# A change to a kernel

A Trainium2 kernel in raw Bass. Each change is traced through the code before it is run; then its result is given, and at the end why.

## The inputs

From the reference program:

~~~python
kernel_name = 'mk_flamingo_gated_d4_seqx_r4_8a89f1'
~~~

The reference program's inputs, by name, type and shape:

~~~text
x: float32 [8, 256, 256]
ctx_768: float32 [8, 256, 192]
mask_BxS_bk0: bool [8, 256]
g_xattn: float32 [4]
g_ffn: float32 [4]
L0_xattn_Wv: float32 [128, 256]
L0_xattn_bv: float32 [128]
L0_xattn_Wt: float32 [128, 192]
L0_xattn_bt: float32 [128]
L0_ffn_router_w: float32 [8, 256]
L0_ffn_router_b: float32 [8]
L0_ffn_w1: float32 [8, 256, 1024]
L0_ffn_b1: float32 [8, 1024]
L0_ffn_w2: float32 [8, 1024, 256]
L0_ffn_b2: float32 [8, 256]
L0_ffn_gamma: float32 [256]
L0_ffn_beta: float32 [256]
L1_xattn_Wq: float32 [256, 256]
L1_xattn_Wkv: float32 [512, 192]
L1_ffn_Wg: float32 [8, 256]
L1_ffn_W1: float32 [8, 682, 256]
L1_ffn_W2: float32 [8, 682, 256]
L1_ffn_W3: float32 [8, 256, 682]
L2_xattn_w_q: float32 [256, 1024]
L2_xattn_w_k: float32 [192, 1024]
L2_xattn_w_v: float32 [192, 1024]
L2_xattn_w_o: float32 [1024, 256]
L2_xattn_b_o: float32 [256]
L2_ffn_gate_w: float32 [8, 256]
L2_ffn_gate_bias: float32 [8]
L2_ffn_w1: float32 [8, 256, 256]
L2_ffn_w3: float32 [8, 256, 256]
L2_ffn_w2: float32 [8, 256, 256]
L2_ffn_sw1: float32 [512, 256]
L2_ffn_sw3: float32 [512, 256]
L2_ffn_sw2: float32 [256, 512]
L3_xattn_Wq: float32 [256, 256]
L3_xattn_bq: float32 [256]
L3_xattn_Wk: float32 [192, 256]
L3_xattn_bk: float32 [256]
L3_xattn_Wv: float32 [192, 256]
L3_xattn_bv: float32 [256]
L3_xattn_Wo: float32 [256, 256]
L3_xattn_bo: float32 [256]
L3_ffn_g_info: float32 [12, 2, 256]
L3_ffn_W_qkv: float32 [256, 768]
L3_ffn_W_proj: float32 [256, 256]
L3_ffn_b_proj: float32 [256]
~~~

## The kernel

This version passes the check below. Parts that the changes do not touch are left out, as marked.

~~~python
import math
from collections import defaultdict
from contextlib import ExitStack
import concourse.bass as bass
from concourse import mybir
F32 = mybir.dt.float32
U8 = mybir.dt.uint8
I32 = mybir.dt.int32
F32R = mybir.dt.float32r
ALU = mybir.AluOpType
ACT = mybir.ActivationFunctionType
AXX = mybir.AxisListType.X
RMAX = bass.bass_isa.ReduceOp.max
P = 128
B, S, D = 8, 256, 256
T = S // P
NT = B * T
DC = D // P
CTX, CK = 192, 96
# ... lines 20 to 23 left out
ROWS = 256
# ... lines 25 to 28 left out
BLOCKS = 8 * XROWS // ROWS + 16
F1T = -(-F1 // P)
F2 = 256
NE = 8
# ... lines 33 to 38 left out
FRONT = 5
# ... lines 40 to 54 left out
class Packed:
    def __init__(self, name, qscale, mask=False, bias=False, clip=False, proj=False, own=False):
# ... lines 57 to 61 left out
        self.base = defaultdict(int)
# ... lines 63 to 73 left out
        self.total = {"ct": 16 * B * ctx, "cs": 2 * B * ctx, "xs": 2 * B, "ws": 6, "qs": 2 * B, "ks": 2 * B,
# ... lines 75 to 78 left out
        for b in range(ROOMS):
            self.total[f"mp{b}"] = self.total[f"mf{b}"] = self.used[b]
# ... lines 81 to 84 left out
L3X = Packed("l3x", 0.25, bias=True, clip=True, proj=True)
L3F = Packed("l3f", 0.25, proj=True, own=True)
class Mix:
    def __init__(self, name, f, ring, cuts, slots, shared):
        self.name, self.f, self.ring, self.cuts, self.slots, self.shared = name, f, ring, cuts, slots, shared
        self.ft = -(-f // P)
        self.up = expert_size(f) - self.ft * D
        self.parts = len(cuts)
        self.first = NBLK if shared else 0
        self.jobs = [tuple(range(shared))] * self.first + [(shared + k,) for k in range(NE + DYN)]
        self.sets = shared + NE + DYN
        self.tiles = [[(w, h) for w in job for h in range(self.ft)] for job in self.jobs]
# ... lines 97 to 110 stand in the diff
        for q in range(ring):
            for part in range(self.parts):
                self.total[f"w{q + ring * part}"] = 16 * len(range(q, self.sets, ring))
            self.total[f"wd{q}"] = 16 * len(range(q, self.sets, ring))
    def columns(self, part):
# ... lines 116 to 118 left out
    def loaded(self, w, part):
        q = f"w{w % self.ring + self.ring * part}"
        return q, self.base[q] + 16 * (w // self.ring + 1)
    def down_loaded(self, w):
        q = f"wd{w % self.ring}"
        return q, self.base[q] + 16 * (w // self.ring + 1)
    def rows_in(self, k):
        q, n = f"xg{(k - self.first) % 4}", (k - self.first) // 4
        return q, self.base[q] + 16 * (n + 1)
# ... lines 128 to 131 left out
L1F = Mix("l1f", F1, 2, (1536, 2816), 14, 0)
L2F = Mix("l2f", F2, 5, (1024,), 14, 2)
def steps(eng, step, chain=None, links=0):
    step(0, 0, True, False)
    with eng.Fori(0, B // 2 - 1) as j:
        if chain:
            chain.loop(j, 2 * links)
        for b in range(2):
            step(j * 2 + 1 + b, 1 - b, False, False)
    if chain:
        chain.leave(B // 2 - 1)
    step(B - 1, 1, False, True)
class Chain:
    def __init__(self, eng, sem, base=0):
        self.eng, self.sem, self.base, self.k, self.total = eng, sem, base, 0, base
    def loop(self, i, per):
        self.total = self.base = self.total + self.k
        self.base = self.total + i * per
        self.k, self.per = 0, per
    def leave(self, n):
        assert self.k == self.per, f"{self.sem}: {self.k} increments in the body, {self.per} said"
        self.total += n * self.per
        self.base, self.k = self.total, 0
    def link(self, ins):
        self.k += 1
        ins.then_inc(self.sem, 1)
        self.eng.wait_ge(self.sem, self.base + self.k)
def build(nc, a, out, layers=8):
    ctx = ExitStack()
    with ctx:
        def sb(name, shape, dt=F32):
            return ctx.enter_context(nc.sbuf_tensor(name, shape, dt))
        def under(name, shape, dt=F32):
            with nc.sbuf_tensor(name, shape, dt) as t:
# ... lines 166 to 179 left out
        w13 = under("w13", [P, 3072])
# ... lines 181 to 183 left out
        raw1 = w13[:, 0:1536].rearrange("p (w c f) -> p w c f", w=3, c=DC)
        raw = {"l1x": raw1, "l3x": raw1, "l3f": w3f[:, :].rearrange("p (w c f) -> p w c f", w=3, c=DC)}
        wq, wk, wv = {}, {}, {}
        wo = {s.name: sb(f"wo_{s.name}", [P, DC, D]) for s in (L3X, L3F)}
        bo = {s.name: sb(f"bo_{s.name}", [P, D]) for s in (L2X, L3X, L3F)}
# ... lines 189 to 192 left out
        wqs = sb("wqs", [P, DC, D]); qg = sb("qg", [P, D])
        EW = expert_size(F1)
        with ExitStack() as packed:
            def lay(name, shape, dt=F32R):
                return packed.enter_context(nc.sbuf_tensor(name, shape, dt))
# ... lines 198 to 203 stand in the diff
            kpack = [lay(f"kpack{b}", [P, 8, S]) for b in range(3)]
            pT16 = [lay(f"pT16_{k}", [P, T * S], F32) for k in range(8)]
            xT16 = lay("xT16", [P, 2, DC, S])
            cT16 = lay("cT16", [CK, 2, 2, S])
            qf = lay("qf", [P, 2, S], F32)
# ... lines 209 to 252 left out
        ARENA = 16 * S + T * NH * 64 + (3 + 8) * 512 + 8 * S
        arena = under("arena", [P, ARENA])
# ... lines 255 to 260 left out
        def cut(n):
            o[0] += n
            return arena[:, o[0] - n:o[0]]
# ... lines 264 to 270 left out
        on = [sb(f"on{t}", [P, D]) for t in range(T)]
        xt2 = arena[:, ARENA - DC * S:ARENA].rearrange("p (c s) -> p c s", c=DC)
        xtb = [xt, xt2]
        guided = 1200
        sq = [arena[:, guided + k * 512:guided + (k + 1) * 512] for k in range(2)]
        gprod = arena[:, guided + 1024:guided + 1536]
        ssq, ssg, inv, inv2 = (arena[:, guided + 2048 + k * NT * NH:guided + 2048 + (k + 1) * NT * NH] for k in range(4))
        hid0 = arena[:, 0:F0 // P * S].rearrange("p (c s) -> p c s", s=S)
        class Room:
            pass
        rooms = {}
        for s in (L1F, L2F):
            r = rooms[s.name] = Room()
            o[0] = 0
            r.all = cut(NT * D).rearrange("p (t d) -> p t d", d=D)
            r.hid = [cut(ROWS) for _ in range(s.slots)]
            n = o[0]
            r.xt = [[split[:, n + k * 1024 + w * 512:n + k * 1024 + w * 512 + 512].rearrange("p (c s) -> p c s", c=DC)
                     for w in range(2)] for k in range(2)]
            o[0] += 2048
# ... lines 291 to 297 stand in the diff
        tmp = scr[:, 0:D]
        z = scr[:, D:2 * D]
        nmax = sb("nmax", [P, NH + 1, T])
        esum = sb("esum", [P, NH, T])
        rec = sb("rec", [P, NH])
        recs = sb("recs", [P, T, NH])
        idle = sb("idle", [P, 3])
# ... lines 305 to 310 left out
        gw = sb("gw", [P, 2, NT])
        slf = sb("slf", [P, 2, NT])
        sli = sb("sli", [P, 2, NT], I32)
# ... lines 314 to 318 left out
        lg = sb("lg", [P, NT, NE]); sel = sb("sel", [P, NT, NE]); gm = sb("gm", [P, NT])
# ... lines 320 to 329 left out
        names = ("x_in", "w0_in", "w0f_in", "att_in", "consts", "tanh", "phase", "out_done", "w3_in", "w2a_in", "w2b_in",
                 "xn", "xnT", "xt", "rq", "rd", "zero")
        g = {n: sem(n) for n in names}
        def group(p, *ns):
            return {n: sem(f"{p}_{n}") for n in ns}
        ph = {"l2x": group("l2x", "ct", "q", "k", "v", "qc", "kc", "vc", "s", "mx", "e", "pT", "pTc", "pv", "oc", "dve",
# ... lines 336 to 342 stand in the diff
        sm = group("sim", "q", "sq", "qc", "prod", "sums", "sqrt", "dve", "pool")
        pk = group("pk", *L1X.total, "dve", "mr", "mc", "qi", "bv", "bp")
        for s in (L1X, L3X, L3F):
            ph[s.name] = pk
        for s, then in ((L1X, L3X), (L3X, L3F)):
            then.base.update((n, s.base[n] + s.total[n]) for n in s.total)
        table = nc.dram_tensor("rows_by_expert", (BLOCKS, ROWS, D), F32, kind="Internal").ap()
# ... lines 350 to 354 left out
        packs = {s.name: s for s in (L1X, L3X, L3F)}
        asked, requests = {}, 0
        for n, one in (("l0x", 1 + B), ("l0f", 1 + B), ("l1x", B), ("l1f", 1), ("l2x", B), ("l2f", 1), ("l3x", B),
                       ("sim", 2)):
# ... lines 359 to 362 left out
        mixes = {s.name: s for s in (L1F, L2F)}
# ... lines 364 to 368 left out
        def _(sp):
            sp.dma_start(x[:, :, :], a["x"].rearrange("b (t p) d -> p (b t) d", p=P)).then_inc(g["x_in"], 16)
            for dst, src in ((w0v[:, :, :], a["w0v"]), (w0t[:, :, :], a["w0t"]), (b0v[:, :], a["b0v"]),
                             (b0t[:, :], a["b0t"]), (gates_x[:, :], a["g_xattn"].partition_broadcast(P)),
                             (gates_f[:, :], a["g_ffn"].partition_broadcast(P))):
                sp.dma_start(dst, src).then_inc(g["w0_in"], 16)
            def contexts(name, sem_in, sem_used, per):
# ... lines 376 to 378 left out
                with sp.Fori(1, B) as n:
# ... lines 380 to 382 left out
            def load_set(s, w, src, free_up=None, free_down=None):
                n = w - s.shared
# ... lines 385 to 388 left out
                else:
                    sp.wait_ge(mo["dy"], s.base["dy"] + 1)
                    e = sp.value_load(dyni[0:1, 0, n - NE:n - NE + 1], min_val=0, max_val=NE - 1)
                    src = src[bass.ds(e, 1), :, :].rearrange("o p w -> (o p) w")
                if free_up:
                    sp.wait_ge(mo["a"], free_up)
                for part in range(s.parts):
                    sp.dma_start(weights(ew, s, w, part), src[:, s.columns(part)]).then_inc(mo[s.loaded(w, part)[0]], 16)
                if free_down:
                    sp.wait_ge(mo["y"], free_down)
                sp.dma_start(set_of(ew, s, w)[:, s.up:], src[:, s.up:]).then_inc(mo[s.down_loaded(w)[0]], 16)
            def first_experts(s, src):
                sp.wait_ge(g["phase"], n_phase[s.name] - 1 - (1 if s.shared else 0))
                for w in range(s.ring):
                    load_set(s, w, src)
            def experts(s, src):
                m, r, at = mo, rooms[s.name], s.base
                def block(k):
# ... lines 407 to 409 left out
                    return bass.ds(sp.value_load(dyni[0:1, 1, e - NE:e - NE + 1], min_val=0, max_val=BLOCKS - 1), 1)
                def rows_for(k):
                    e = k - s.first
                    if e == 0:
                        sp.wait_ge(m["sc"], at["sc"] + 16 * 2 * NT)
                    if e == NE:
                        sp.wait_ge(m["dy"], at["dy"] + 1)
                    if e >= 4:
                        sp.wait_ge(m["tp"], at["tp"] + k - 3)
                    sp.dma_start(r.rows[e % 4], table[block(k), :, :].rearrange("o (t p) d -> p (o t) d", p=P))\
                        .then_inc(m[f"xg{e % 4}"], 16)
                if not s.shared:
                    for k in range(3):
                        rows_for(k)
                for k, job in enumerate(s.jobs):
# ... lines 425 to 431 left out
                    if e >= 0:
                        to = block(k)
                        sp.wait_ge(m["yo"], at["yo"] + k + 1)
                        sp.dma_start(table[to, :, :].rearrange("o (t p) d -> p (o t) d", p=P), r.y[e % 4])\
                            .then_inc(m[f"ys{e % 4}"], 16)
            def packing(s):
                m, at = pk, s.base
# ... lines 439 to 461 left out
                for n in range(-3, B):
                    ahead = 0 <= n + 2 < B
                    if ahead:
                        if n >= 1:
                            sp.wait_ge(m["st"], at["st"] + n * NH)
                        if n == -2:
                            sp.wait_ge(m["ones"], at["ones"] + s.total["ones"])
# ... lines 469 to 491 left out
            if "l1f" in run:
                first_experts(L1F, a["we1"])
                experts(L1F, a["we1"])
            if "l2f" in run:
                first_experts(L2F, a["we2"])
            if "l2x" in run:
                contexts("l2x", ph["l2x"]["ct"], ph["l2x"]["v"], L2X.vjobs)
            if "l2f" in run:
                experts(L2F, a["we2"])
            if "l3x" in run:
                packing(L3X)
# ... lines 503 to 508 left out
        def _(pool):
# ... lines 510 to 521 left out
            def select(t, fill, base, pattern, cm, op=ALU.not_equal):
                pool.wait_ge(g["consts"], done[0])
                nc.gpsimd.affine_select(out=t, in_=t, compare_op=op, fill=fill, base=base,
# ... lines 525 to 558 left out
            later = [(raw["l3x"][0:r, w, :, :], a[f"{v}_l3x"]) for w, (v, r) in enumerate((("wq", P), ("wk", CK), ("wv", CK)))]
            loads += [(bo["l2x"][:, :], a["bo_l2x"].partition_broadcast(P))]
            loads += [(raw["l3f"][:, w, :, :], a[f"{v}_l3f"]) for w, v in enumerate(("wq", "wk", "wv"))]
            for s in (L3X, L3F):
# ... lines 563 to 567 left out
            for dst, src in loads:
                pool.dma_start(dst, src).then_inc(g["att_in"], 16)
# ... lines 570 to 573 left out
            def split_packed(s):
                at = s.base["ws"]
                for w, r in enumerate((P, s.kdim, s.kdim)):
                    high = w16[s.name][w][0]
                    nc.gpsimd.tensor_copy(high[0:r, :, :], raw[s.name][0:r, w, :, :]).then_inc(pk["ws"], 1)
                pool.wait_ge(pk["ws"], at + 3)
                for w, r in enumerate((P, s.kdim, s.kdim)):
                    high, low = w16[s.name][w]
                    nc.gpsimd.tensor_tensor(low[0:r, :, :], raw[s.name][0:r, w, :, :], high[0:r, :, :], ALU.subtract)\
                        .then_inc(pk["ws"], 1)
# ... lines 584 to 589 stand in the diff
                if s is L3X:
                    nc.gpsimd.memset(qx[:, :].bitcast(F32), 0.0).then_inc(m["qi"], 1)
                    pool.wait_ge(m["qi"], 1)
                    for j in range(2):
                        rows = qx[64 * j + 32:64 * j + 64, :].rearrange("p (r c) -> p r c", c=NX + 2)[:, :, 0:NX]
                        rows = rows.rearrange("p r (g k) -> p r g k", k=NH)[:, :, :, j]
                        nc.gpsimd.affine_select(out=rows, in_=rows, compare_op=ALU.not_equal, fill=1.0, base=-17,
                                                pattern=[[0, 8], [0, NREG]], channel_multiplier=1).then_inc(m["qi"], 1)
                        pool.wait_ge(m["qi"], 2 + j)
                def parts(dst, src, done, k):
                    nc.gpsimd.tensor_copy(dst[:, 0, :, :], src).then_inc(m[done], 1)
                    pool.wait_ge(m[done], at[done] + 2 * k + 1)
                    nc.gpsimd.tensor_tensor(dst[:, 1, :, :], src, dst[:, 0, :, :], ALU.subtract).then_inc(m[done], 1)
                def made(what, n):
                    b, k = s.place[what, n]
                    pool.wait_ge(m[f"mp{b}"], at[f"mp{b}"] + k + 1)
                def filled(what, n):
                    b, k = s.place[what, n]
# ... lines 608 to 624 left out
                    nc.gpsimd.tensor_scalar(w, w, math.exp(EXP_HIGH), math.exp(EXP_LOW), ALU.min, ALU.max)\
                        .then_inc(m["cl"], 1)
                if not s.own:
                    root({"asked": asked[s.name]}, 1, rstd[:, :], rstd[:, :], mhalf[:, 0:T])
                if s.proj:
# ... lines 630 to 635 stand in the diff
                        if s.clip and 0 <= n < B and by_pool(h + 1) > by_pool(h):
                            clamp(n, h)
                        if h == 4 and ahead:
                            filled("xT", n + 3)
                            parts(xT16, xt[:, :, :], "xs", n + 3)
# ... lines 641 to 654 left out
            def mixture(s):
                m, r, at = mo, rooms[s.name], s.base
# ... lines 657 to 665 left out
                all_rows = table.rearrange("b s d -> (b s) d")
# ... lines 667 to 672 left out
                pool.wait_ge(m["sl"], at["sl"] + 1)
                for t in range(NT):
                    for w in range(2):
                        nc.gpsimd.indirect_dma_start(
                            all_rows, bass.IndirectOffsetOnAxis(ap=sli[:, w, t:t + 1], axis=0), r.all[:, t, :], None)\
                            .then_inc(m["sc"], 16)
                for w in range(s.ring, s.sets):
                    split_set(w)
                if s.shared:
                    pool.wait_ge(g["w3_in"], 16 * 3)
                    split_packed(L3X)
                    split_packed(L3F)
                if not s.shared:
                    for sem_, jobs, pairs in (("w2b_in", 22, later2[2:4]), ("w2a_in", 23, later2[0:2])):
                        pool.wait_ge(m["a"], at["a"] + s.a0[jobs])
                        for dst, src in pairs:
# ... lines 689 to 702 stand in the diff
                    with pool.Fori(0, B) as n:
                        root(l0x, n + 2, norms[:, :], norms[:, :], mhalf[:, 0:2 * T])
                elif name == "l0f":
                    root(l0f, 1, rstda[:, :], rstda[:, :], mhalf[:, 0:NT])
                    if "l1x" in run:
                        pool.wait_ge(g["att_in"], 16 * g["n_loads"])
                        split_packed(L1X)
                    with pool.Fori(0, B) as n:
# ... lines 711 to 720 left out
                else:
                    m = ph[name]
                    def normalise(n, ahead):
                        for h in range(NH):
                            pool.wait_ge(m["e"], n * NH + h + 1)
                            nc.gpsimd.tensor_tensor(esum[:, h, :], esum[:, h, :], minus1[:, 0:T], ALU.pow)\
                                .then_inc(m["psum"], 1)
                            pool.wait_ge(m["psum"], n * NH + h + 1)
                            p3 = prob[h % 3].rearrange("p (t k) -> p t k", t=T)
                            nc.gpsimd.tensor_tensor(p3, p3, esum[:, h, :].rearrange("p (t o) -> p t o", o=1)
# ... lines 731 to 740 stand in the diff
            stt, ts, tt = V.scalar_tensor_tensor, V.tensor_scalar, V.tensor_tensor
            def root(m, k, ins):
                ins.then_inc(g["rq"], 1)
                dve.wait_ge(g["rd"], m["asked"] + k)
            def stats(ch, m, k, srcs):
# ... lines 746 to 748 left out
                V.memset(idle[:, 0:1], 0.0)
# ... lines 750 to 753 left out
            LN = 2
# ... lines 755 to 758 left out
            def all_stats(ch, m, first=B - 1):
# ... lines 760 to 762 left out
                V.memset(idle[:, 0:1], 0.0)
# ... lines 764 to 767 left out
            def normalise(n, b):
                for t in range(T):
                    r = bass.ds(n * T + t, 1)
                    ts(xnb(b, t), x[:, n * T + t, :], mva[:, r, 0], rstda[:, r],
                       ALU.subtract, ALU.mult).then_inc(g["xn"], 1)
            def add_to_x(n, t, branch, scalar):
                return stt(x[:, n * T + t, :], branch, scalar, x[:, n * T + t, :], ALU.mult, ALU.add)
            def similarity():
                ch = Chain(dve, l0x["dve"])
                all_stats(ch, l0x, 0)
                V.memset(idle[:, 2:3], 0.0).then_inc(l0x["fin"], 1)
                normalise(0, 0)
                def finish(n, b):
# ... lines 781 to 785 left out
                    V.memset(idle[:, 1:2], 0.0).then_inc(l0x["fin"], 1)
                def step(n, b, first, last):
                    if not last:
                        if not first:
                            dve.wait_ge(g["xnT"], n)
                        normalise(n + 1, 1 - b)
# ... lines 792 to 801 left out
                V.memset(idle[:, 0:1], 0.0).then_inc(g["phase"], 1)
            def feed_forward():
                ch = Chain(dve, l0f["dve"])
                all_stats(ch, l0f, 0)
                normalise(0, 0)
                def step(n, b, first, last):
                    if not last:
                        dve.wait_ge(g["xnT"], entries("l0f", n))
                        normalise(n + 1, 1 - b)
# ... lines 811 to 815 left out
                    V.memset(idle[:, 1:2], 0.0).then_inc(l0f["yc"], 1)
                    stats(ch, l0f, n + 2, zs)
                    for t in range(T):
                        ch.link(ts(zs[t], zs[t], mv[:, t, 0:1], rstd[:, t:t + 1], ALU.subtract, ALU.mult))
                        ch.link(tt(zs[t], zs[t], gam[:, :], ALU.mult))
                        ch.link(tt(zs[t], zs[t], bet[:, :], ALU.add))
# ... lines 822 to 827 stand in the diff
                def statistics(n):
                    for t in range(T):
                        ins = V.bn_stats(bst[:, t, :], x[:, n * T + t, :])
                    ch.link(ins)
                    V.memset(idle[:, 0:1], 0.0)
# ... lines 833 to 847 left out
                def heads(n, ahead, steps_=None):
                    for h in steps_ or range(LAG, NH + LAG):
# ... lines 850 to 852 left out
                                            AXX, ALU.max, negate=True).then_inc(m["mx"], 1)
                        if h >= LAG:
                            k = h - LAG
                            dve.wait_ge(m["pT"], n * NH + k + 1)
                            if k >= 8:
# ... lines 858 to 865 stand in the diff
                def finish(n):
                    for t in range(T):
                        dve.wait_ge(m["y"], n * T + T)
                        ch.link(tt(tmp, bank[7][:, t * S:(t + 1) * S], bo[s.name][:, :], ALU.add))
                        if t == T - 1:
# ... lines 871 to 887 stand in the diff
            def packing(s, gi):
                m, at = pk, s.base
                ch = Chain(dve, m["dve"], at["dve"])
                gate = (tgf if s.own else tgx)[:, gi:gi + 1]
                def made(what, n):
# ... lines 893 to 974 left out
                def with_registers(n):
                    src, done = made("rg", n)
                    filled("z0", n)
                    stt(on[0][:, :], on[0][:, :], wcol[:, 0:1], src[:, 0:D], ALU.mult, ALU.add).then_inc(done, 1)
                def finish(n):
                    src, done = made("y", n)
                    dve.wait_ge(m["xb"], at["xb"] + n + 1)
                    rows = x[:, n * T:(n + 1) * T, :]
                    stt(rows, src[:, :].rearrange("p (t d) -> p t d", t=T), gate, rows, ALU.mult, ALU.add).then_inc(done, 1)
                if not s.own:
# ... lines 985 to 990 stand in the diff
                    for c in range(DC):
                        ins = ts(scr[:, c * P:(c + 1) * P], ones[:, :], bv3[:, c:c + 1], None, ALU.mult)
                    ins.then_inc(m["bv"], 1)
                    dve.wait_ge(m["bp"], 1)
                    ch.link(tt(bot[:, :], bank[4][:, 0:D], bo[s.name][:, :], ALU.add))
# ... lines 996 to 999 left out
                for n in range(-3, B + 2):
                    for h in range(NH):
# ... lines 1002 to 1011 left out
                        if h == 1 and s.own and 0 <= n < B:
                            register_maximum(n)
                        if h in (5, 7) and 0 <= n - 1 < B:
                            outputs(n - 1, h // 2 - 2)
                        if h == 8 and s.own and 0 <= n - 1 < B:
# ... lines 1017 to 1022 stand in the diff
                            register_outputs(n)
                        if h == 13 and n + 4 < B:
                            normal(n + 4)
                        if n == B and h < B - 1 and not s.own:
                            filled(last, h)
# ... lines 1028 to 1030 left out
                s.total["dve"] = ch.k
                if s is L1X:
                    L3X.base["dve"] = ch.k
                if s is L3X:
                    L3F.base["dve"] = at["dve"] + ch.k
                V.memset(idle[:, 0:1], 0.0).then_inc(g["phase"], 1)
            def mixture(s, gi):
                m, r, at = mo, rooms[s.name], s.base
# ... lines 1039 to 1042 left out
                        .then_inc(g["xn"], 1)
                dve.wait_ge(m["lg"], at["lg"] + B)
                full = [P, NT, NE]
                gmv = gm[:, :].rearrange("p (t o) -> p t o", o=1)
                ch.link(V.tensor_copy(lg[:, :, :], bank[0][:, 0:NT * NE].rearrange("p (t e) -> p t e", t=NT)))
                ch.link(V.tensor_reduce(gm[:, :], lg[:, :, :], AXX, ALU.max))
# ... lines 1049 to 1055 stand in the diff
                    ch.link(tt(lg[:, :, :], sel[:, :, :],
                               gb2[:, :].rearrange("p (o e) -> p o e", o=1).broadcast_to(full), ALU.add))
                rank = scr[:, 0:NT * NE * NE].rearrange("p (t e j) -> p t e j", e=NE, j=NE)
                four = [P, NT, NE, NE]
                of_e = lg[:, :, :].rearrange("p t (e o) -> p t e o", o=1).broadcast_to(four)
                of_j = lg[:, :, :].rearrange("p t (o j) -> p t o j", o=1).broadcast_to(four)
# ... lines 1062 to 1065 left out
                ch.link(tt(rank, rank, lower, ALU.mult))
                ch.link(V.tensor_reduce(lg[:, :, :], rank, AXX, ALU.add))
                ch.link(tt(lg[:, :, :], lg[:, :, :], larger[:, :, :], ALU.add))
                ch.link(ts(larger[:, :, :], lg[:, :, :], 0.5, None, ALU.is_lt))
                ch.link(ts(lg[:, :, :], lg[:, :, :], 1.5, None, ALU.is_lt))
                V.memset(idle[:, 0:1], 0.0).then_inc(m["mk"], 1)
# ... lines 1072 to 1078 stand in the diff
                    ch.link(V.reciprocal(gm[:, :], gm[:, :]))
                    ch.link(tt(sel[:, :, :], sel[:, :, :], gmv.broadcast_to(full), ALU.mult))
                ch.link(ts(sel[:, :, :], sel[:, :, :], tgf[:, gi:gi + 1], None, ALU.mult))
                part = [scr[:, w * NT * NE:(w + 1) * NT * NE].rearrange("p (t e) -> p t e", e=NE) for w in range(3)]
                dve.wait_ge(m["rk"], at["rk"] + 1)
                upto = [scr[:, (3 + w) * NT * NE:(4 + w) * NT * NE].rearrange("p (t e) -> p t e", e=NE) for w in range(2)]
# ... lines 1085 to 1098 left out
                ch.link(V.tensor_copy(sli[:, :, :], slf[:, :, :]))
                V.memset(idle[:, 0:1], 0.0).then_inc(m["sl"], 1)
# ... lines 1101 to 1121 left out
                ch.link(stt(unused, dynf[:, 0, :], NE - 0.5, dbase[:, 1, :], ALU.is_gt, ALU.mult))
# ... lines 1123 to 1125 left out
                V.memset(idle[:, 0:1], 0.0).then_inc(m["dy"], 1)
                for w in range(2):
                    ch.link(tt(part[w], sel[:, :, :], both[w][:, :, :], ALU.mult))
                    ch.link(V.tensor_reduce(gw[:, w, :], part[w], AXX, ALU.add))
# ... lines 1130 to 1145 left out
                for k in range(len(s.jobs)):
# ... lines 1147 to 1149 left out
                        low_part(k + 2)
                    if k + 1 < len(s.jobs):
                        hidden(k + 1, 0)
                    if k < s.first:
                        dve.wait_ge(m["y"], at["y"] + k + 1)
# ... lines 1155 to 1165 stand in the diff
                V.memset(idle[:, 0:1], 0.0).then_inc(g["phase"], 1)
            def guide():
                ch = Chain(dve, sm["dve"])
                q16 = lambda t: t.rearrange("p (h e) -> p h e", h=NH)
                all_stats(ch, sm)
                V.memset(idle[:, 2:3], 0.0).then_inc(sm["qc"], 1)
                normalise(0, 0)
# ... lines 1173 to 1177 left out
                def step(n, b, first, last):
                    if not last:
                        dve.wait_ge(g["xnT"], entries("sim", n))
                        normalise(n + 1, 1 - b)
                    dve.wait_ge(sm["q"], n + 1)
                    heads = bass.ds(n * T * NH, T * NH)
# ... lines 1184 to 1191 left out
                V.memset(idle[:, 0:1], 0.0).then_inc(sm["sums"], 1)
# ... lines 1193 to 1206 left out
                ch.link(stt(t1, regm[:, :], -FAR, t0, ALU.mult, ALU.add))
                ch.link(V.tensor_reduce(ss[:, 0:1], t1, AXX, ALU.max))
                ch.link(stt(t1, regm[:, :], FAR, t0, ALU.mult, ALU.add))
                ch.link(ts(t1, t1, -1.0, None, ALU.mult))
                ch.link(V.tensor_reduce(ss[:, 1:2], t1, AXX, ALU.max))
                assert ch.base + ch.k == SIM_STEPS_BEFORE, ch.base + ch.k
# ... lines 1213 to 1221 left out
                ch.link(stt(kp[:, :, 0], t1, -FAR, nreg, ALU.mult, ALU.mult))
                ch.link(stt(kp[:, :, 1], t0, -FAR, nreg, ALU.mult, ALU.mult))
                V.memset(idle[:, 0:1], 0.0).then_inc(g["phase"], 1)
# ... lines 1225 to 1229 left out
            for name in run[1:]:
# ... lines 1231 to 1234 left out
                elif name == "l1f":
                    mixture(L1F, 1)
                elif name == "l2x":
                    attention(L2X, 2)
                elif name == "l2f":
                    mixture(L2F, 2)
# ... lines 1241 to 1243 left out
        def _(act):
            A = nc.scalar.activation
            def copy(dst, src):
                return A(dst, src, ACT.Copy)
# ... lines 1248 to 1251 left out
            def similarity():
                turned("l0x", 0)
                def step(n, b, first, last):
# ... lines 1255 to 1257 left out
                    for k, bias in enumerate((b0v, b0t)):
                        A(qT[:, k, :], bank[k][:, 0:S], ACT.Identity, bias=bias[:, 0:1]).then_inc(l0x["vtc"], 1)
                    for k, bias in enumerate((b0v, b0t)):
                        A(kT[:, k, :], bank[k][:, 0:S], ACT.Square, bias=bias[:, 0:1]).then_inc(l0x["vtc"], 1)
                steps(act, step)
            def feed_forward():
                turned("l0f", 0, 0, 4)
                def step(n, b, first, last):
                    for j in range(F0 // P):
                        act.wait_ge(l0f["h"], n * (F0 // P) + j + 1)
                        A(hid0[:, j, :], bank[j % 4][:, 0:S], ACT.Relu, bias=b01[:, j:j + 1]).then_inc(l0f["hc"], 1)
# ... lines 1269 to 1271 left out
            def attention(s):
# ... lines 1273 to 1289 left out
                def heads(n, steps_=None):
                    nf = 0
                    for h in steps_ or range(LAG, NH + LAG + 2):
                        if h < NH:
                            act.wait_ge(m["mx"], n * NH + h + 1)
                            if h >= 3:
                                act.wait_ge(m["pT"], n * NH + h - 2)
                            for t in range(T):
# ... lines 1298 to 1304 stand in the diff
                            nf += 1
                    assert steps_ or nf == s.fills
# ... lines 1307 to 1313 stand in the diff
                heads(B - 1)
            def packing(s):
                m, at = pk, s.base
                def made(what, n):
                    b, k = s.place[what, n]
# ... lines 1319 to 1327 left out
                def projected(what, n, dst, used, bias):
# ... lines 1329 to 1331 left out
                    if s.bias:
                        for j in range(2):
                            ins = A(dst[:, j, :], src[:, j * S:(j + 1) * S], ACT.Identity, bias=bias[:, j:j + 1])
                    else:
                        ins = copy(dst[:, :, :], halves(src))
# ... lines 1337 to 1351 left out
                def exponent(n, h):
# ... lines 1353 to 1356 left out
                    A(pT16[i % 8][:, :], bank[2 + h % 2][:, :], ACT.Exp, scale=s.qscale).then_inc(m["e"], 1)
                def register_weights(n):
# ... lines 1359 to 1362 left out
                    A(pX[:, :], src[0:NX, 0:S], ACT.Exp, bias=nmx[0:NX, 1:2], scale=s.qscale).then_inc(done, 1)
# ... lines 1364 to 1414 left out
                            registers(n + 1)
            def mixture(s):
                m, r, at = mo, rooms[s.name], s.base
                for n in range(B):
                    if n >= 2:
# ... lines 1420 to 1426 stand in the diff
                def silu(k, i):
                    n = s.a0[k] + i
                    rr = hidden_rows(s.f, s.tiles[k][i][1])
                    act.wait_ge(m["a"], at["a"] + n + 1)
                    if n >= 4:
                        act.wait_ge(m["hid"], at["hid"] + n - 3)
                    A(sil[n % 4][rr, :], bank[n % 4][0:rr.stop - rr.start, 0:ROWS], ACT.Silu).then_inc(m["sil"], 1)
                def results(k):
                    e = k - s.first
                    act.wait_ge(m["y"], at["y"] + k + 1)
                    if e >= 4:
                        act.wait_ge(m[f"ys{e % 4}"], at[f"ys{e % 4}"] + 16 * (e // 4))
# ... lines 1439 to 1451 left out
            def guide():
                turned("sim", 0)
                def step(n, b, first, last):
# ... lines 1455 to 1459 left out
                    A(sq[b], bank[b][:, :], ACT.Square).then_inc(sm["sq"], 1)
                steps(act, step)
                act.wait_ge(sm["sums"], 1)
                A(inv, ssq, ACT.Sqrt).then_inc(sm["sqrt"], 1)
            act.wait_ge(g["w0_in"], 16 * 6)
            A(tgx[:, :], gates_x[:, :], ACT.Tanh).then_inc(g["tanh"], 1)
            A(tgf[:, :], gates_f[:, :], ACT.Tanh).then_inc(g["tanh"], 1)
            similarity()
            act.wait_ge(g["consts"], g["n_consts"])
            act.dma_start(table.rearrange("b s d -> (b s) d").rearrange("(p k) d -> p k d", p=P),
# ... lines 1470 to 1483 left out
        def _(pe):
# ... lines 1485 to 1553 left out
            def attention(s):
# ... lines 1555 to 1563 left out
                def project(n):
                    pe.wait_ge(g["xt"], entries(s.name, n) + 1)
                    pe.wait_ge(m["ct"], n * 16 + 16)
                    for w, what, kt_, of, mk in ((w_q, "q", DC, xt, 0), (w_k, "k", s.kt, ct, 1)):
                        for j in range(s.qjobs):
                            job = mk * s.qjobs + j
                            if job >= 7:
                                pe.wait_ge(m["qc"], n * s.qjobs + job - 6)
                            for k in range(2):
                                gr = 2 * j + k
                                dst = bank[s.jobs[job]][:, k * S:(k + 1) * S]
# ... lines 1575 to 1581 stand in the diff
                        if job - 7 < s.qjobs:
                            pe.wait_ge(m["qc"], n * s.qjobs + job - 6)
                        else:
                            pe.wait_ge(m["kc"], n * s.qjobs + job - 6 - s.qjobs)
                        t, c0 = j // 2, (j % 2) * 512
                        for c in range(s.kt):
# ... lines 1588 to 1631 left out
                def heads(n, ahead):
                    gr = 0
                    for h in range(LAG, NH + LAG + 1):
# ... lines 1635 to 1638 left out
                        if h == FRONT + 1 and ahead:
# ... lines 1640 to 1648 left out
                            ins = mm(bank[7][:, t * S:(t + 1) * S], oTs[:, c, t * P:(t + 1) * P],
                                     wo[s.name][:, c, :], start=c == 0, stop=c == s.groups - 1)
                        ins.then_inc(m["y"], 1)
                pe.wait_ge(g["phase"], n_phase[s.name] - 1)
                pe.wait_ge(g["w2a_in"], 16 * 2)
# ... lines 1654 to 1660 stand in the diff
                    first_heads(n + 1)
                    finish(n)
                heads(B - 1, False)
                finish(B - 1)
            def packing(s):
                m, at = pk, s.base
# ... lines 1667 to 1717 left out
                def heads_of(n, h):
# ... lines 1719 to 1732 left out
                    if 0 <= n < B:
                        if h % 8 == 0:
                            pe.wait_ge(m[f"nl{h // 8}"], at[f"nl{h // 8}"] + 32 * n + 32)
                        if n == 0 and h == 0:
                            pe.wait_ge(m["ones"], at["ones"] + s.total["ones"])
# ... lines 1738 to 1860 left out
            def mixture(s, wg):
                m, r, at = mo, rooms[s.name], s.base
                name = s.name
                def logits(n):
# ... lines 1865 to 1869 left out
                    ins.then_inc(m["lg"], 1)
# ... lines 1871 to 1882 left out
                pe.wait_ge(m["mk"], at["mk"] + 1)
                mm(bank[1][:, 0:NT * NE], strict[:, :], lg[:, :, :].rearrange("p t e -> p (t e)"), start=True, stop=True)
                mm(bank[1][:, NT * NE:2 * NT * NE], ones[:, :], lg[:, :, :].rearrange("p t e -> p (t e)"), start=True, stop=True)\
                    .then_inc(m["rk"], 1)
# ... lines 1887 to 1960 left out
            for name in run[1:]:
# ... lines 1962 to 1967 left out
                elif name == "l1f":
                    mixture(L1F, wg1)
                elif name == "l2f":
                    mixture(L2F, wg2)
# ... lines 1972 to 1974 left out
def kernel(**inputs):
# ... lines 1976 to 1984 left out
    def per_expert(w1, w2, w3):
# ... lines 1986 to 1995 left out
        return np.concatenate([p.reshape(P, -1) for p in parts + [rows(down, -(-f // P))]], axis=1)
# ... lines 1997 to 2000 left out
    shared = [(n["L2_ffn_sw1"][F2 * e:F2 * e + F2], n["L2_ffn_sw3"][F2 * e:F2 * e + F2],
               n["L2_ffn_sw2"][:, F2 * e:F2 * e + F2]) for e in range(2)]
    we2 = np.stack([per_expert(n["L2_ffn_w1"][e], n["L2_ffn_w3"][e], n["L2_ffn_w2"][e]) for e in range(NE)]
                   + [per_expert(*t) for t in shared])
# ... lines 2005 to 2037 left out
~~~

## The check

Each version is built for the chip and then run in the instruction-level simulator with its race detector on. The run must end, and the outputs must be finite and agree with the reference within bounds. A version can fail by a data race, a semaphore race, a deadlock, NaN or inf, wrong values, a read of memory that it has not written, or a refusal by the build. The simulator fills memory that was never written with NaN and refuses most reads of bytes that still belong to an earlier tile.

## Change 1, to the kernel above

~~~diff
--- before.py
+++ after.py
@@ -97,14 +97,15 @@
         self.a0 = [sum(len(t) for t in self.tiles[:k]) for k in range(len(self.jobs) + 1)]
         self.job_of = [k for k, t in enumerate(self.tiles) for _ in t]
         self.base = defaultdict(int)
-        self.total = {"lg": B, "gd": 1, "ga": 1, "rk": 1, "mk": 1, "sl": 1, "dy": 1, "sc": 16 * 2 * NT,
+        self.total = {"lg": B, "gd": 1, "gx": 1, "rk": 1, "mk": 1, "sl": 1, "dy": 1, "sc": 16 * 2 * NT,
                       "wh": self.parts * self.sets, "ws": self.parts * self.sets,
                       "tp": len(self.jobs), "xh": len(self.jobs), "xl": len(self.jobs), "y": len(self.jobs),
                       "yo": len(self.jobs)}
         for n in ("a", "sil", "hid"):
             self.total[n] = self.a0[-1]
-        for q in range(4):
-            self.total[f"gt{q}"] = 16 * 2 * NT // 4
+        self.total["ga"] = B
+        for q in range(3):
+            self.total[f"gt{q}"] = 16 * 2 * T * len(range(q, B, 3))
         for q in range(4):
             self.total[f"xg{q}"] = 16 * len(range(q, NE + DYN, 4))
             self.total[f"ys{q}"] = 16 * len(range(q, NE + DYN, 4))
@@ -198,6 +199,8 @@
             qpack = [lay(f"qpack{b}", [P, 8, S]) for b in range(3)]
             v16 = [lay(f"v16_{b}", [P, T, NH * 17], F32) for b in range(4)]
             oT16 = lay("oT16", [P, 4, S], F32)
+            with nc.sbuf_tensor("back16", [P, 3 * 2 * T * D], F32) as back16:
+                pass
             wqs16 = lay("wqs16", [P, 2, DC, D])
             wks16 = lay("wks16", [CK, 2, DC, D])
             wvs16 = lay("wvs16", [CK, 2, DC, D])
@@ -291,7 +294,8 @@
             r.rows = [cut(2 * D).rearrange("p (t d) -> p t d", d=D) for _ in range(4)]
             r.y = [cut(2 * D).rearrange("p (t d) -> p t d", d=D) for _ in range(4)]
             assert o[0] <= ARENA, (o[0], ARENA)
-            r.back = arena[:, 0:2 * NT * D].rearrange("p (t d) -> p t d", d=D)
+            r.back = [(back16 if s.shared else w13)[:, k * 2 * T * D:(k + 1) * 2 * T * D].rearrange("p (w t d) -> p w t d", w=2, t=T)
+                      for k in range(3)]
         assert o[0] <= ARENA, (o[0], ARENA)
         scr = sb("scr", [P, NT * NE * NE])
         sil = [sb(f"sil{k}", [P, ROWS]) for k in range(4)]
@@ -336,7 +340,7 @@
                            "y", "yr", "pn", "psum")}
         l0x = group("l0x", "fin", "ct", "vt", "vtc", "dots", "dg", "rows", "dve")
         l0f = group("l0f", "yc", "h", "hc", "y", "dve")
-        mo = group("mo", "lg", "gd", "ga", "rk", "mk", "sl", "dy", "sc", "gt0", "gt1", "gt2", "gt3",
+        mo = group("mo", "lg", "gd", "gx", "rk", "mk", "sl", "dy", "sc", "gt0", "gt1", "gt2", "ga",
                    "w0", "w1", "w2", "w3", "w4", "wd0", "wd1", "wd2", "wd3", "wd4", "wh", "ws", "xg0", "xg1", "xg2", "xg3",
                    "ys0", "ys1", "ys2", "ys3", "tp", "xh", "xl", "a", "sil", "hid", "y", "yo", "dve")
         L2F.base.update(L1F.total)
@@ -584,6 +588,9 @@
             def packing(s):
                 m, at = pk, s.base
                 pool.wait_ge(g["phase"], n_phase[s.name] - 1)
+                if s is L3X:
+                    for n in range(2):
+                        gather(L2F, n)
                 if not s.own:
                     for b in range(3):
                         nc.gpsimd.memset(kpack[b][:, :, :].bitcast(F32), 1.0).then_inc(m["ones"], 1)
@@ -630,6 +637,8 @@
                     with_bias(0)
                 for n in range(-3, B + 1):
                     ahead = 0 <= n + 3 < B
+                    if s is L3X and 2 <= n + 5 < B:
+                        gather(L2F, n + 5)
                     if ahead and not s.own:
                         context(n + 3)
                     for h in range(NH):
@@ -689,14 +698,17 @@
                             pool.dma_start(dst, src).then_inc(g[sem_], 16)
                 for q in range(4):
                     pool.wait_ge(m[f"ys{q}"], at[f"ys{q}"] + s.total[f"ys{q}"])
-                for t in range(NT):
+            all_rows = table.rearrange("b s d -> (b s) d")
+            def gather(s, n):
+                m, at = mo, s.base
+                if n >= 3:
+                    pool.wait_ge(m["ga"], at["ga"] + n - 2)
+                for t in range(T):
                     for w in range(2):
                         nc.gpsimd.indirect_dma_start(
-                            r.back[:, 2 * t + w, :], None, all_rows,
-                            bass.IndirectOffsetOnAxis(ap=sli[:, w, t:t + 1], axis=0)).then_inc(m[f"gt{t // 4}"], 16)
-                if not s.shared:
-                    for dst, src in later:
-                        pool.dma_start(dst, src).then_inc(g["w3_in"], 16)
+                            rooms[s.name].back[n % 3][:, w, t, :], None, all_rows,
+                            bass.IndirectOffsetOnAxis(ap=sli[:, w, n * T + t:n * T + t + 1], axis=0))\
+                            .then_inc(m[f"gt{n % 3}"], 16)
             for name in run:
                 if name == "l0x":
                     root(l0x, 1, rstda[:, :], rstda[:, :], mhalf[:, 0:NT])
@@ -731,10 +743,16 @@
                                                     .broadcast_to([P, T, S]), ALU.mult).then_inc(m["pn"], 1)
                             if h == 0 and ahead:
                                 root(m, n + 2, rstd[:, :], rstd[:, :], mhalf[:, 0:T])
+                    gather(L1F, 0)
+                    gather(L1F, 1)
                     root(m, 1, rstd[:, :], rstd[:, :], mhalf[:, 0:T])
-                    with pool.Fori(0, B - 1) as n:
-                        normalise(n, True)
-                    normalise(B - 1, False)
+                    for n in range(B):
+                        normalise(n, n < B - 1)
+                        if n + 2 < B:
+                            gather(L1F, n + 2)
+                    pool.wait_ge(mo["ga"], L1F.base["ga"] + B)
+                    for dst, src in later:
+                        pool.dma_start(dst, src).then_inc(g["w3_in"], 16)
         @block.vector
         def _(dve):
             V = nc.vector
@@ -822,6 +840,16 @@
                         ch.link(add_to_x(n, t, zs[t], tgf[:, 0:1]))
                 steps(dve, step, ch, 2 + 6 * T)
                 V.memset(idle[:, 0:1], 0.0).then_inc(g["phase"], 1)
+            def add_rows(ch, s, n):
+                m, at = mo, s.base
+                dve.wait_ge(m[f"gt{n % 3}"], at[f"gt{n % 3}"] + 16 * 2 * T * (n // 3 + 1))
+                for w in range(2):
+                    for t in range(T):
+                        r = n * T + t
+                        ins = stt(x[:, r, :], rooms[s.name].back[n % 3][:, w, t, :], gw[:, w, r:r + 1], x[:, r, :],
+                                  ALU.mult, ALU.add)
+                    ch.link(ins)
+                V.memset(idle[:, 0:1], 0.0).then_inc(m["ga"], 1)
             def attention(s, gi):
                 m = ph[s.name]
                 ch = Chain(dve, m["dve"])
@@ -858,8 +886,9 @@
                                 dve.wait_ge(m["pv"], n * s.groups + (k - 8) // s.per + 1)
                             V.tensor_copy(probT[k % 8][:, :], bank[3 + k % 2][:, :]).then_inc(m["pTc"], 1)
                         if h == LAG and ahead:
+                            add_rows(ch, L1F, n + 1)
                             statistics(n + 1)
-                        if isinstance(n, int) and n == B - 1 and 0 <= h - 4 < B - 1 and not steps_:
+                        if n == B - 1 and 0 <= h - 4 < B - 1 and not steps_:
                             stats_of(h - 4)
                         if h == FRONT and ahead:
                             front(n + 1)
@@ -871,17 +900,16 @@
                             V.memset(idle[:, 1:2], 0.0).then_inc(m["yr"], 1)
                         ch.link(add_to_x(n, t, tmp, tgx[:, gi:gi + 1]))
                 V.memset(idle[:, 2:3], 0.0).then_inc(m["yr"], 1)
+                add_rows(ch, L1F, 0)
                 statistics(0)
                 front(0)
                 projected(0)
                 heads(0, False, range(LAG))
-                with dve.Fori(0, B - 1) as n:
-                    ch.loop(n, 2 * T + LN)
+                for n in range(B - 1):
                     heads(n, True)
                     projected(n + 1)
                     heads(n + 1, False, range(LAG))
                     finish(n)
-                ch.leave(B - 1)
                 heads(B - 1, False)
                 finish(B - 1)
                 V.memset(idle[:, 0:1], 0.0).then_inc(g["phase"], 1)
@@ -985,6 +1013,8 @@
                     for b in range(4):
                         ones_ = v16[b][:, :, :].rearrange("p t (h e) -> p t h e", h=NH)[:, :, :, 16:17]
                         ch.link(V.memset(ones_, 1.0))
+                    if s is L3X:
+                        add_rows(ch, L2F, 0)
                     statistics(0)
                 normal(0)
                 if s.bias:
@@ -1017,6 +1047,8 @@
                             with_registers(n - 1)
                         if h == 9 and s.mask and 0 <= n + 3 < B:
                             queries(n + 3)
+                        if h == 8 and n + 4 < B and s is L3X:
+                            add_rows(ch, L2F, n + 4)
                         if h == 10 and n + 4 < B and not s.own:
                             statistics(n + 4)
                         if h == 12 and s.own and 0 <= n < B:
@@ -1049,7 +1081,7 @@
                 ch.link(tt(sel[:, :, :], lg[:, :, :], gmv.broadcast_to(full), ALU.subtract))
                 V.memset(idle[:, 0:1], 0.0).then_inc(m["gd"], 1)
                 if s.shared:
-                    dve.wait_ge(m["ga"], at["ga"] + 1)
+                    dve.wait_ge(m["gx"], at["gx"] + 1)
                     ch.link(V.tensor_reduce(gm[:, :], sel[:, :, :], AXX, ALU.add))
                     ch.link(V.reciprocal(gm[:, :], gm[:, :]))
                     ch.link(tt(sel[:, :, :], sel[:, :, :], gmv.broadcast_to(full), ALU.mult))
@@ -1072,7 +1104,7 @@
                 ch.link(tt(second[:, :, :], lg[:, :, :], larger[:, :, :], ALU.subtract))
                 both = (larger, second)
                 if not s.shared:
-                    dve.wait_ge(m["ga"], at["ga"] + 1)
+                    dve.wait_ge(m["gx"], at["gx"] + 1)
                 ch.link(tt(sel[:, :, :], sel[:, :, :], lg[:, :, :], ALU.mult))
                 if not s.shared:
                     ch.link(V.tensor_reduce(gm[:, :], sel[:, :, :], AXX, ALU.add))
@@ -1155,11 +1187,8 @@
                         rows = x[:, 2 * k:2 * k + 2, :]
                         stt(rows, bank[4 + k % 2][:, :].rearrange("p (t d) -> p t d", t=2), tgf[:, gi:gi + 1], rows,
                             ALU.mult, ALU.add).then_inc(m["yo"], 1)
-                for t in range(NT):
-                    if t % 4 == 0:
-                        dve.wait_ge(m[f"gt{t // 4}"], at[f"gt{t // 4}"] + 16 * 8)
-                    for w in range(2):
-                        ch.link(stt(x[:, t, :], r.back[:, 2 * t + w, :], gw[:, w, t:t + 1], x[:, t, :], ALU.mult, ALU.add))
+                for q in range(4):
+                    dve.wait_ge(m[f"ys{q}"], at[f"ys{q}"] + s.total[f"ys{q}"])
                 s.total["dve"] = ch.k
                 if not s.shared:
                     L2F.base["dve"] = at["dve"] + ch.k
@@ -1298,7 +1327,7 @@
                                 ins = A(prob[h % 3][:, t * S:(t + 1) * S], bank[h % 3][:, t * S:(t + 1) * S], ACT.Exp,
                                         bias=nmax[:, h, t:t + 1], accum_out=esum[:, h, t:t + 1])
                             ins.then_inc(m["e"], 1)
-                        if h == FRONT + 1 and not isinstance(n, int):
+                        if h == FRONT + 1 and n < B - 1:
                             front(n + 1)
                         if nf < s.fills and h == min((nf + 1) * 2 * s.per - 1 + LAG + 2, NH + LAG + 1):
                             gathered(n, nf)
@@ -1307,7 +1336,7 @@
                 front(0)
                 projected(0)
                 heads(0, range(LAG))
-                with act.Fori(0, B - 1) as n:
+                for n in range(B - 1):
                     heads(n)
                     projected(n + 1)
                     heads(n + 1, range(LAG))
@@ -1420,7 +1449,7 @@
                         act.wait_ge(m["lg"], at["lg"] + n - 1)
                     turned(s.name, n, n % 2)
                 act.wait_ge(m["gd"], at["gd"] + 1)
-                A(sel[:, :, :], sel[:, :, :], ACT.Exp).then_inc(m["ga"], 1)
+                A(sel[:, :, :], sel[:, :, :], ACT.Exp).then_inc(m["gx"], 1)
                 def high_part(k):
                     act.wait_ge(m["tp"], at["tp"] + k + 1)
                     copy(r.xt[k % 2][0], bank[6 + k % 2][:, :].rearrange("p (c s) -> p c s", c=DC)).then_inc(m["xh"], 1)
@@ -1575,7 +1604,7 @@
                                 for c in range(kt_):
                                     ins = mm(dst, w[:, c, gr * P:(gr + 1) * P], of[:, c, :], start=c == 0, stop=c == kt_ - 1)
                             ins.then_inc(m[what], 1)
-                    if isinstance(n, int):
+                    if n == 0:
                         pe.wait_ge(g["w2b_in"], 16 * 2)
                     for j in range(s.vjobs):
                         job = 2 * s.qjobs + j
@@ -1654,7 +1683,7 @@
                 front(0)
                 project(0)
                 first_heads(0)
-                with pe.Fori(0, B - 1) as n:
+                for n in range(B - 1):
                     heads(n, True)
                     pe.wait_ge(m["oc"], (n + 1) * s.fills)
                     project(n + 1)
~~~

### Trace

1. The hunks, in order.
 - Mix totals: `ga` becomes B, `gx` is new with 1, and `gt0..gt2` get 16\*2\*T\*len(range(q,B,3)); `gt3` goes.
 - `back16`, [P, 3072] F32, is allocated and released just before `wqs16`.
 - `r.back` becomes three slots of 1024 columns, in `w13` for L1F and in `back16` for L2F.
 - Semaphore list: `gx` in, `gt3` out.
 - Pool `packing`: L3X gathers L2F batches 0 and 1, then n+5 at the head of each trip.
 - Pool `mixture`: the gather and the `later` loads leave; a function `gather` appears.
 - Pool L2X: gathers of L1F, a Python loop, then a `ga` wait and the `later` loads.
 - DVE: `add_rows`, called in L2X and L3X; the L2X loop is unrolled; the mixture tail waits on `ys`.
 - ACT and PE: the L2X loops are unrolled, `isinstance` tests are replaced, and the exponential signals `gx`.

2. Slot shapes. One batch is w=2, t=2, 256 columns = 1024; three make 3072, the exact width of `w13` and `back16`. `back[n % 3][:, w, t, :]` is [P, 256], one table row per partition. `sli[:, w, n*T+t : n*T+t+1]` reaches at most column 15 of NT=16. These fit.

3. Counts of `gt`. Batches 0, 3, 6 use gt0, batches 1, 4, 7 use gt1, and batches 2, 5 use gt2. Four DMAs of 16 make 64 per batch, so the totals are 192, 192 and 128. `add_rows` waits `16 * 2 * T * (n // 3 + 1)`: n=0 gives 64, n=3 gives 128, n=6 gives 192. L2F starts at bases 192, 192, 128 through `L2F.base.update(L1F.total)`. The Trainium skill's DMA page warns that two transfers in flight on one semaphore can satisfy an intermediate wait. Only the four DMAs of one batch share it here, and all four are waited for. Batch n+3 is issued only after `ga` for batch n, which DVE raises after the full count. No semaphore ambiguity arises.

4. Counts of `ga`. Gather n≥3 waits at+n-2. For n=3 that is 1, so batch 0 has been added; for n=7 it is 5, so batches 0..4, including slot 1's previous user 4, have been added. L2F's base is 8, and L1F makes exactly eight increments (one before `statistics(0)`, seven at h==LAG). The release is sound: `ch.link(ins)` waits for the last read of the slot before the signalling memset.

5. Could L2X deadlock? Pool issues batches 0 and 1, then serves `root(m, 1)`. DVE waits gt0≥64, adds, then asks for the root. In trip n=0 pool normalises batch 0, serving root n+2 at h==0, and DVE's heads(0) needs gather 1, already issued. After normalise(0), gather 2 needs no wait. Middle trip n=3: DVE's heads(3) needs batch 4, issued after normalise(2), whose `ga` wait 2 was met in heads(0). Last: gather 7 is issued after normalise(5) and needed in heads(6). The closing wait for 8 is met in heads(6), before normalise(7) needs anything more. No cycle.

6. Could L3X deadlock? Batches 0 and 1 are issued right after the phase wait. Pool trip n=-3 gathers 2, and n=2 gathers 7. DVE adds 0 before `statistics(0)` and n+4 at h==8, before `statistics(n+4)` at h==10. DVE trip -3 needs batch 1; trip 3 needs batch 7, issued at pool trip 2. Pool trip n waits ga≥8+n+3, which is batch n+2, added in DVE trip n-2. With this `ga` wait Pool waits only on an earlier DVE trip. All eight batches are added exactly once.

7. Same-engine hazards inside `add_rows`. For w=0, rows t=0 and t=1 are written and only the last is linked; w=1 reads both. The Trainium skill gives VectorE a strict FIFO and states that a read after write needs a semaphore or an intervening op. The wait on the t=1 instruction supplies it for t=1, and t=0 is the earlier op. The next reader, `bn_stats`, follows the second link. `gw` was linked when written and has its own buffer. Both tensor inputs start at partition 0, so the two-input quadrant hazard is absent.

8. Who reads x between the mixture and the deferred sums? L2X uses `statistics(n)` after `add_rows(n)`, and `finish(n)` comes later. `stats_of` covers batches 0..6 during heads(7), after every addition. L3X has the same order. The shared-expert sum touches x earlier and commutes with the routed sum.

9. Removed gt wait at the end of `mixture`. It also guaranteed that the `ys` stores had finished reading `r.y` in the arena before `phase`. The new loop `dve.wait_ge(m[f"ys{q}"], ...)` supplies this directly. Pool keeps its own `ys` waits before any gather, so table rows have landed. L2F scatters into the table only after L2X, when DVE has consumed every L1F gather. `sli` is rewritten only then, too.

10. Does the gather into `w13` collide? Columns 0:1536 were last read by pool in `split_packed(L1X)`, long before, and its results were used by L1X. The new L3X contents arrive by `later`, now after `pool.wait_ge(mo["ga"], L1F.base["ga"] + B)`. The consumer waits `g["w3_in"], 16 * 3`. For columns 1536:3072, `w3f` or another tenant could lie there; the lines that place it (181 to 183) are left out. `raw["l3f"]` is loaded early and split in L2F, so a slice there would be overwritten, but no printed line makes it one.

11. Does `back16` destroy weights? It covers `wqs16`, `wks16` and `wvs16` (1024 columns each, 3072 together). L3X and L3F are split in L2F before the gather. If `w16["l3x"]` named these buffers the weights would be lost. Its definition is left out. The buffers sit inside the `packed` stack beside `EW`, where expert weights appear to share the space. Contents made during L2F would be hard to keep there, which fits L1X-only buffers that are dead by L3X. No printed line shows a clash. The gather starts after the L3X phase wait.

12. Unrolled loops. ACT: `h == FRONT + 1 and n < B - 1` could fire in `heads(0, range(LAG))` only if LAG > 6. DVE's `range(LAG, NH + LAG)` must reach h==FRONT=5, so LAG ≤ 5 and h=6 is never in that prefix. `front(n+1)` fires for n=0..6, seven times, as before. PE: `n == 0` takes the `w2b_in` wait once, before the first v projection. DVE's stats test still excludes prefix calls through `not steps_`. The chain no longer needs loop accounting; plain links count up from zero.

13. `gx` replaces `ga` in the ACT increment and in both DVE waits, total 1, with base 1 in L2F. The semaphore count does not rise, and released overlays add no space. `gather` is defined in the pool function before the dispatch loop that calls `packing`. Chain totals in `packing` use `ch.k`, so L3F's base absorbs the 16 new links.

14. Weighing. Counts, slot reuse, table lifetime and arena release all close on printed lines. The riskiest new access is the gather into `w13`, closed against the L3X reload by the `ga` wait of B. The remaining risk is the unprinted tenancy of `w13`'s upper half and of the buffers under `back16`, which would give wrong values or a race. The forecast is a pass.

Verdict before the run: it passes the check (chance of passing: 71 in 100).

### Result

The version failed with a data race.

~~~text
RaceCondition: Serialization hazard (Pool instruction with Q7 core 2 reading SBUF partitions 32-47 then Pool instruction with Q7 core 0 reading SBUF partitions 32-47): the earlier instruction completes at semaphore $157 >= 256 and engine Pool has only waited for $157 >= 192 when the current instruction issues; two Q7 cores both reading, or both writing, the same 16 SBUF partitions at the same time can corrupt data and hang the Pool engine (seen on trn2 hardware). Make the Pool engine wait for the earlier instruction's completion before it issues the current one.
Earlier instruction:
I-3962 :  PL DMACopy out=[dt.float32@back16_set+768:[[3072, 128], [1, 256]]] in=[dt.float32@rows_by_expert_set:[[256, 20480], [1, 256]], dt.int32@sli_set+17:[[32, 128], [1, 1]], R[Pool_last_index_3960]] queue=qPoolDynamic mode=Copy oob_is_err=True cce_op=AluOpType.bypass single_packet=False ant_dge_precooked=False  update:S[mo_gt0]+=16
Current instruction:
I-3980 :  PL TensorScalarAffineSelect out=[dt.float32r@qx_set+20992:[[656, 32], [82, 8], [16, 5]]] in=[R[Pool_val_1065353216_3981], dt.float32r@qx_set+20992:[[656, 32], [82, 8], [16, 5]]] base=-17 pattern=[[0, 8], [0, 5]] channel_multiplier=1 compare_op=AluOpType.not_equal fill_value=nan  update:S[pk_qi]++1
~~~

## Trying a fix

The message pairs two Pool instructions. The earlier is the gather of L2F batch 0 with w=1, t=1: `back16` offset 768 is the slot's fourth row, and `sli` offset 17 is NT + 1. Its completion count is `mo_gt0` at L1F's 192 plus 64, hence 256; Pool stands at 192. The current one is an `affine_select` on `qx`, whose rows start at partition `64 * j + 32`. Pool counts its cores from that start, so core 0 reads 32-47 while core 2 may still read `sli` there. Both j are exposed. Change 1 set this off by placing `gather(L2F, n)` for batches 0 and 1 ahead of the `qx` setup. The repair must separate the two. Issuing the gathers after the last `qi` wait does so with waits Pool already makes.

~~~diff
--- before.py
+++ after.py
@@ -589,7 +589,4 @@
                 m, at = pk, s.base
                 pool.wait_ge(g["phase"], n_phase[s.name] - 1)
-                if s is L3X:
-                    for n in range(2):
-                        gather(L2F, n)
                 if not s.own:
                     for b in range(3):
@@ -604,4 +601,6 @@
                                                 pattern=[[0, 8], [0, NREG]], channel_multiplier=1).then_inc(m["qi"], 1)
                         pool.wait_ge(m["qi"], 2 + j)
+                    for n in range(2):
+                        gather(L2F, n)
                 def parts(dst, src, done, k):
                     nc.gpsimd.tensor_copy(dst[:, 0, :, :], src).then_inc(m[done], 1)
~~~

Both selects have completed at `qi` 3 before the first L2F gather issues, so neither can overlap it. The setup waits only on Pool's own increments, so the DVE wait in `add_rows(ch, L2F, 0)` still ends, and no count or buffer changes. The remaining risk is a left-out Pool instruction of L3X that starts above partition 0 while a gather is in flight, or a tenant under `back16`. The patch more likely passes than not. Chance of passing: 70 in 100.

The patched version passed the check.

The run confirms that issuing the two gathers after the last `qi` wait removes the race; the patched version was not run on a chip. The patch cures the fault. It gives up only the overlap of gathers 0 and 1 with the `kpack` memsets and the `qx` setup, and keeps the deferred gathers. Nothing printed shows another place to mend.

## Why change 1 failed

The deciding rule comes from the message: two Q7 cores may not both read, or both write, the same 16 partitions at once. The tensors need not be the same. Before the change, DVE's `gt` waits at the end of `mixture` stood ahead of `phase`, so every L2F gather had completed before the selects. A chip is exposed too: the message reports corruption and Pool hangs on trn2. The Trainium skill's GPSIMD page agrees that consecutive Pool instructions are no barrier between cores.

The trace in hindsight. Step 6 placed batches 0 and 1 "right after the phase wait" and tested only for deadlock. No step visited the next Pool instructions or compared their start partitions with that of `sli`.

Step 9 saw in the removed DVE `gt` waits only the `ys` guarantee. The replacement loop waits on `ys` alone, so `pool.wait_ge(g["phase"], n_phase[s.name] - 1)` no longer covers a gather. The printed diff shows this.

Step 14 called the `w13` gather the riskiest access and named buffer tenancy as the remaining risk; that was false, because the overlap of Q7 cores was open. The tenancy doubts of steps 10 and 11 were not faults that the check found: the patched version keeps both buffer choices and passes. The counts in steps 3 and 6 hold.

To carry over. When a Pool-issued indirect DMA moves away from the wait that covered its completion, compare the start partition of its index operand with those of the Pool compute instructions before and after its new place. If different Q7 cores would both read, or both write, the same 16 partitions, Pool must wait for the earlier instruction's completion before it issues the later one, even when the tensors differ.
